# A change to a kernel

A Trainium2 kernel in raw Bass. Each change is traced through the code before it is run; then its result is given, and at the end why.

## The kernel

This version passes the check below. Parts that the changes do not touch are left out, as marked.

~~~python
from contextlib import ExitStack
import concourse.bass as bass
from concourse import mybir
P = 128
F32 = mybir.dt.float32
BF16 = mybir.dt.bfloat16
I32 = mybir.dt.int32
I16 = mybir.dt.int16
ALU = mybir.AluOpType
ACT = mybir.ActivationFunctionType
X = mybir.AxisListType.X
BIG = 1.0e30
# ... lines 13 to 15 left out
SLOPE = 0.2
def graph_layers(nc, x, xT, src, dst, etype, w0, w1, W, WT, attn_src, attn_dst, out):
    N, D = x.shape
    E = src.shape[0]
    R = W.shape[0]
    H, HD = attn_src.shape
    DC = D // P
    NT = -(-N // P) + 1
    NP_ = NT * P
    ET = -(-E // P)
    TAIL = E - (ET - 1) * P
    CHUNKS = 16
    LEN = -(-(ET + NT - 2) // CHUNKS)
    STEPS = CHUNKS * LEN
    BLK = -(-STEPS // P)
    KP = BLK * P
    FULL = (ET - 1) // P
    REST = (ET - 1) - FULL * P
    RH = R * H
    SCAN = LEN * P
    NACC = 4
    assert P == CHUNKS * H and  D == H * HD
    def dram(name, shape, dt):
        return nc.dram_tensor(name, shape, dt, kind="Internal").ap()
    edge_rows_d = dram("edge_rows_d", [KP, 4 * P], F32)
# ... lines 41 to 48 stand in the diff
    carry_d = dram("carry_d", [P, 2], F32)
    with ExitStack() as ctx:
        def sb(name, shape, dt):
            return ctx.enter_context(nc.sbuf_tensor(name, shape, dt))
        def sem(name):
            return ctx.enter_context(nc.semaphore(name))
        nodes = sb("nodes", [P, NT * D], F32)
        region = sb("region", [P, 2 * DC * NP_], F32)
        ZW = STEPS * H
        edge_z = sb("edge_z", [P, ZW], F32)
        dst_t = sb("dst_t", [P, KP], F32)
        type_t = sb("type_t", [P, KP], F32)
        local_t = sb("local_t", [P, KP], F32)
        idx_t = sb("idx_t", [P, KP], I32)
        mask_t = sb("mask_t", [P, KP], F32)
        ident = sb("ident", [P, P], F32)
        iota_row = sb("iota_row", [P, P], F32)
        before = sb("before", [P, P], BF16)
        part = sb("part", [P, 1], F32)
        minus_half = sb("minus_half", [P, 1], F32)
        iota8 = sb("iota8", [P, R], F32)
        idx_slot = sb("idx_slot", [P, 16], I32)
        ps = ctx.enter_context(nc.psum_tensor("ps", [P, 8, 512], F32))
        HALF = DC * NP_
        assert D * NT <= HALF
        def view(base, at, *shape):
            n = 1
            for s in shape:
                n *= s
            v = base[:, at:at + n]
            names = "abcd"[:len(shape)]
            if len(shape) > 1:
                v = v.rearrange(f"p ({' '.join(names)}) -> p {' '.join(names)}",
                                **{k: s for k, s in zip(names, shape)})
            return v
# ... lines 84 to 128 left out
        xs = [view(edge_z, o + DC * P * h, DC, P) for h in range(2)]; o += 2 * DC * P
        sums = [sb("sums0", [P, 4, D], F32)]
        zeros = sums[0][:, :, :].rearrange("p u n -> p (u n)")[:, 0:NZ]
        sums.append(view(edge_z, o, 4, D)); o += 4 * D
        eqj = view(edge_z, o, 2 * P).bitcast(BF16).rearrange("p (u e) -> p u e", u=4); o += 2 * P
        assert o <= ZW
        row16 = [sb(f"row16_{h}", [P, 4, P], I16) for h in range(2)]
        dup = sb("dup", [P, 8], F32)
        dup2 = sb("dup2", [P, 8], F32)
        o = 2 * KP + 2 * DC * D
        parts = [view(edge_z, o + NACC * D * h, NACC, D) for h in range(1)]; o += NACC * D
        parts.append(sums[0])
        o2 = 2 * KP + 2 * DC * D + 512 + 512 + 1024 + 2 * DC * P
# ... lines 142 to 148 stand in the diff
        veps = [sb(f"veps{h}", [P, 1], F32) for h in range(2)]
        agg2 = [sb(f"agg2_{h}", [P, 2], F32) for h in range(2)]
        rstd = [sb(f"rstd{h}", [P, 1], F32) for h in range(2)]
# ... lines 152 to 158 stand in the diff
        bsel = view(region, o, 4, H); o += 4 * H
# ... lines 160 to 167 stand in the diff
        keep = view(region, o, SCAN + 1); o += SCAN + 1
        d_row = view(region, o, P + 1); o += P + 1
        s_row = view(region, o, P); o += P
        run = view(region, o, P); o += P
# ... lines 172 to 175 left out
        d_prev = view(region, o, 1); o += 1
        d_next = view(region, o, 1); o += 1
        k_first = view(region, o, 2); o += 2
        ends = view(region, o, 4); o += 4
# ... lines 180 to 185 stand in the diff
        AW = D + H
        o = 0
        acc = view(region, o, NT * AW); o += NT * AW
        h_slot = view(region, o, 16, D); o += 16 * D
# ... lines 190 to 192 left out
        w_col = view(region, o, 16, H); o += P
        den = [view(region, o + 2 * H * h, 2, H) for h in range(2)]; o += 4 * H
        res = [view(region, o + D * h, D) for h in range(2)]; o += 2 * D
        fin = [view(region, o + D * h, D) for h in range(2)]; o += 2 * D
        assert o <= 2 * HALF
# ... lines 198 to 206 stand in the diff
            den_made rden_made res_made sum_made fstats_made fstats_seen faggr_made fveps_made frstd_made
            fin_made""".split()
# ... lines 209 to 223 stand in the diff
        stored = [sem(f"stored{h}") for h in range(2)]
        h_stored = [sem(f"h_stored{q}") for q in range(4)]
        scattered = [[sem(f"scattered{h}{u}") for u in range(4)] for h in range(2)]
        gath = [sem(f"gath{k}") for k in range(16)]
        block = ctx.enter_context(nc.Block())
        ds = bass.ds
        NQ = STEPS // 4
        ITN = NT // 2
        ITS = LEN
        assert NT % 2 == 0 and NT < ITS
        SU = {}
        def rows_left(eng, h, times):
            if isinstance(times, int) and times <= 0:
                return
            for u in range(4):
                eng.wait_ge(scattered[h][u], 16 * times)
        def read_tiles(eng, at, n):
# ... lines 241 to 246 stand in the diff
            def do(ins):
                n[0] += 1
                ins.then_inc(setup, 1)
                v.wait_ge(setup, n[0])
# ... lines 251 to 253 left out
            v.memset(xT_sb[:, :, N:NP_], 0.0).then_inc(pads_set, 1)
# ... lines 255 to 257 left out
            do(v.tensor_copy(part[:, :], pt_i))
            do(v.tensor_copy(iota8[:, :], it_i[:, 0:R]))
# ... lines 260 to 267 left out
            for b in range(BLK):
                last = v.tensor_scalar(kf[:, b:b + 1], kh[:, 2:3], float(P // CHUNKS * b), None, ALU.add)
            do(last)
            v.wait_ge(edges_in, 16 * 9)
            for a in range(3):
                last = v.tensor_copy(rows_f[:, :, a * P:(a + 1) * P], rows_i[:, a, :, :])
# ... lines 274 to 279 left out
            for b in range(BLK):
                last = v.tensor_scalar(cf[:, b:b + 1], cf[:, b:b + 1], part[:, 0:1], float(P * b), ALU.add, ALU.add)
# ... lines 282 to 299 left out
            for c in range(DC):
                for a in range(2):
                    last = v.tensor_scalar(blk[:, c, a * H + 4 * c:a * H + 4 * c + 4], hsel[:, 0:4],
# ... lines 303 to 306 left out
            for b in range(BLK):
                last = v.tensor_scalar(step_local[:, b, :], step_f[:, b, 0:P], j128[:, b:b + 1], None, ALU.subtract)
# ... lines 309 to 327 left out
            for c in range(DC):
                v.tensor_copy(wab[:, c, 0:RH].rearrange("p (r h) -> p r h", r=R), wps[:, c, :, 0, :])
                last = v.tensor_copy(wab[:, c, RH:2 * RH].rearrange("p (h r) -> p r h", r=R), wps[:, c, :, 1, :])
# ... lines 331 to 338 left out
            def match_sources(it):
                for q in range(4):
# ... lines 341 to 345 left out
                    for u in range(4):
                        last = v.tensor_scalar(eq[h][:, u, :], row16[h][:, u, :], src_t[:, ds(k + u, 1)],
                                               None, ALU.is_equal)
                    last.then_inc(onehots, 1)
                    v.wait_ge(onehots, g + 1)
                    for u in range(4):
                        last = v.tensor_tensor_reduce(out=eqj[:, u, :], in0=eq[h][:, u, :], in1=before[:, :], scale=1.0,
                                                      scalar=0.0, op0=ALU.mult, op1=ALU.add,
                                                      accum_out=dup[:, 4 * h + u:4 * h + u + 1])
                    last.then_inc(eq_used, 1)
                    v.wait_ge(eq_used, g + 3)
                    v.scalar_tensor_tensor(out=dup2[:, 4 * h:4 * h + 4], in0=dup[:, 4 * h:4 * h + 4], scalar=1.0,
                                           in1=trash_t[:, ds(k, 4)], op0=ALU.min,
                                           op1=ALU.mult).then_inc(dup_scaled, 1)
                    v.wait_ge(dup_scaled, g + 1)
                    rows_left(v, h, 2 * it + q // 2 - 1)
                    v.tensor_tensor(idx_slot[:, 4 * q:4 * q + 4], dup2[:, 4 * h:4 * h + 4],
                                    src_t[:, ds(k, 4)], ALU.add).then_inc(slots_ready, 1)
            match_sources(0)
            with v.Fori(1, ITS) as it:
                match_sources(it)
            v.wait_ge(sums_copied, NQ + 2)
            v.wait_ge(x_in, 32)
            for h in range(2):
# ... lines 370 to 379 stand in the diff
                    v.tensor_tensor(tmp[h], ps[:, h, 0:D], tmp[h], ALU.add).then_inc(x0_used, 1)
                for h in range(2):
                    v.wait_ge(x0_used, 2 * it + h + 3)
                    v.scalar_tensor_tensor(out=tmp[h], in0=tmp[h], scalar=0.0, in1=nodes[:, ds((2 * it + h) * D, D)],
                                           op0=ALU.max, op1=ALU.add).then_inc(relu_made, 1)
                for h in range(2):
                    v.wait_ge(relu_made, 2 * it + h + 1)
                    v.bn_stats(stats[h][:, :], tmp[h]).then_inc(stats_made, 1)
                for h in range(2):
                    v.wait_ge(stats_made, 2 * it + h + 1)
                    v.sem_inc(stats_seen, 1)
                    v.bn_aggr(agg2[h][:, :], stats[h][:, :]).then_inc(aggr_made, 1)
                for h in range(2):
                    v.wait_ge(aggr_made, 2 * it + h + 1)
                    v.tensor_scalar(veps[h][:, :], agg2[h][:, 1:2], LN_EPS, None, ALU.add).then_inc(veps_made, 1)
                for h in range(2):
                    v.wait_ge(rstd_made, 2 * it + h + 1)
                    v.wait_ge(xt_ps, 2 * it + h + 1)
# ... lines 398 to 404 stand in the diff
            v.memset(lmax, 0.0).then_inc(keep_made, 1)
            v.wait_ge(first_turned, 1)
            v.tensor_copy(d_first, ps[:, 5, 0:1])
            v.tensor_copy(d_row[:, 0:1], ps[:, 5, 0:1]).then_inc(first_out, 1)
# ... lines 409 to 461 stand in the diff
            v.tensor_tensor(k_first[:, 0:1], d_first, d_prev, ALU.is_equal)
            v.tensor_tensor(k_first[:, 1:2], d_row[:, 0:1], d_next, ALU.is_equal).then_inc(ends_made, 1)
            v.wait_ge(ends_made, 2)
# ... lines 465 to 468 left out
            v.tensor_tensor(ends[:, 1:2], lead[:, P - 1:P], k_first[:, 0:1], ALU.mult)
            v.tensor_tensor(ends[:, 3:4], lead[:, P - 1:P], k_first[:, 1:2], ALU.mult).then_inc(ends_made, 1)
            v.memset(cres[0:H, 0, 0:1], 0.0)
            v.memset(cres[0:H, 1, CHUNKS:CHUNKS + 1], 0.0)
            v.wait_ge(ends_io, 32)
            v.tensor_tensor_scan(cres[0:H, 0, 1:CHUNKS + 1], crow[0:H, :, 1], crow[0:H, :, 0], 0.0, ALU.mult, ALU.max)
# ... lines 475 to 480 stand in the diff
                                 ALU.mult, ALU.max).then_inc(shifted, 1)
            v.wait_ge(shifted, 2)
            v.tensor_tensor(s_T, s_T, fwd, ALU.subtract).then_inc(shifted, 1)
# ... lines 484 to 486 left out
            def add_sums(g, tile):
                for u in range(4):
                    v.wait_ge(segs, 4 * g + u + 9)
                    v.wait_ge(added, 4 * g + u + 4)
                    v.tensor_tensor(acc[:, ds(tile[u] * AW, AW)], ps[:, u, 0:AW], acc[:, ds(tile[u] * AW, AW)],
                                    ALU.add).then_inc(added, 1)
            def weigh(it, q):
# ... lines 494 to 498 left out
                for u in range(4):
                    v.wait_ge(gath[4 * q + u], 16 * (ITS + it + 1))
# ... lines 501 to 551 left out
        def _(sp):
# ... lines 553 to 577 left out
            sp.dma_start(step_rows_d.rearrange("(b p) a e -> p b a e", p=P), step16).then_inc(steps_stored, 16)
# ... lines 579 to 581 left out
            def source_rows(it):
                for q in range(4):
                    sp.wait_ge(eq_used, 4 * it + q + 1)
                    sp.dma_start(row16[q % 2][:, :, :],
                                 step_rows_d[ds(16 * it + 4 * q, 4), 0, :].partition_broadcast(P)).then_inc(row_in[q % 2], 16)
            source_rows(0)
            sp.wait_ge(setup, SU["end"])
# ... lines 589 to 594 left out
            with sp.Fori(1, ITS) as it:
                source_rows(it)
            for h in range(2):
                rows_left(sp, h, 2 * ITS)
            with sp.Fori(0, ITN) as it:
                for h in range(2):
# ... lines 601 to 638 stand in the diff
            sp.wait_ge(ends_made, 3)
            sp.dma_start(ends_d, ends).then_inc(ends_io, 16)
            sp.wait_ge(ends_io, 16)
            sp.dma_start(crow[0:H, :, :], ends_d.rearrange("(c h) f -> h c f", h=H)).then_inc(ends_io, 16)
            sp.wait_ge(ends_made, 4)
            for a in range(2):
                sp.dma_start(carry_d.rearrange("(c h) f -> h f c", h=H)[:, a, :],
                             cres[0:H, a, a:a + CHUNKS], allow_slow_non_contiguous=True).then_inc(carry_io, 16)
            sp.wait_ge(carry_io, 32)
            sp.dma_start(carry, carry_d).then_inc(carry_io, 16)
            with sp.Fori(0, (NT - 2) // 2) as it:
                for h in range(2):
                    sp.wait_ge(fin_made, 2 * it + h + 3)
                    sp.dma_start(out[ds((2 * it + h) * P, P), :], fin[h]).then_inc(stored[h], 16)
            sp.wait_ge(fin_made, NT - 2 + 3)
            sp.dma_start(out[(NT - 2) * P:N, :], fin[0][0:N - (NT - 2) * P, :]).then_inc(stored[0], 16)
            sp.wait_ge(stored[0], 16 * ((NT - 2) // 2 + 2))
            sp.wait_ge(stored[1], 16 * ((NT - 2) // 2 + 1))
        @block.gpsimd
        def _(g):
# ... lines 659 to 668 left out
            def scatter(it):
                for q in range(4):
# ... lines 671 to 673 left out
                    for u in range(4):
                        if not isinstance(it, int) or q:
                            g.wait_ge(scattered[1 - h][u], 16 * (2 * it + (q + 1) // 2))
                        g.sem_inc(pool_turns, 1)
                        g.indirect_dma_start(sums_d[u],
                                             bass.IndirectOffsetOnAxis(ap=idx_slot[:, 4 * q + u:4 * q + u + 1], axis=0),
                                             sums[h][:, u, :], None, bounds_check=node_bound, oob_is_err=True,
                                             compute_op=ALU.add).then_inc(scattered[h][u], 16)
            g.wait_ge(zeroed, 16 * NACC)
            scatter(0)
            with g.Fori(1, ITS) as it:
                scatter(it)
# ... lines 686 to 699 stand in the diff
                    g.sem_inc(pool_turns, 1)
                    for u in range(4):
                        k = 4 * q + u
                        g.indirect_dma_start(a_slot[:, k, :], None, a_rows,
                                             bass.IndirectOffsetOnAxis(ap=idx_slot[:, k:k + 1], axis=0),
                                             bounds_check=row_bound, oob_is_err=True).then_inc(gath[k], 16)
            for q in range(4):
                g.wait_ge(h_stored[q], 16 * (NT + 1))
# ... lines 708 to 714 stand in the diff
                        g.indirect_dma_start(h_slot[:, k, :], None, h_rows,
                                             bass.IndirectOffsetOnAxis(ap=idx_slot[:, k:k + 1], axis=0),
                                             bounds_check=row_bound, oob_is_err=True).then_inc(gath[k], 16)
            with g.Fori(0, ITN) as it:
# ... lines 719 to 722 left out
        def _(a):
# ... lines 724 to 726 left out
            a.sem_inc(y_done, 2)
            with a.Fori(0, ITN) as it:
                for h in range(2):
                    a.wait_ge(y_ps, 2 * it + h + 1)
                    a.copy(xs0[h], xT_sb[:, :, ds((2 * it + h) * P, P)]).then_inc(y_x, 1)
                for h in range(2):
                    a.wait_ge(y_ps, 2 * it + h + 3)
                    a.copy(y_sb[:, ds((2 * it + h) * D, D)], ps[:, h, 0:D]).then_inc(y_done, 1)
            for b in range(BLK):
# ... lines 736 to 740 left out
                a.copy(src_t[:, cols], bank[:, P:2 * P]).then_inc(tables_out, 1)
            a.sem_inc(counts_copied, 2)
            a.sem_inc(sums_copied, 2)
            def copy_sums(it, q):
# ... lines 745 to 747 left out
                a.copy(sums[h][:, :, :],
                       ps[:, 2 + 2 * h:4 + 2 * h, :].rearrange("p b (u n) -> p (b u) n", u=2)).then_inc(sums_copied, 1)
            def evacuate(it):
                for q in range(4):
                    a.wait_ge(counts_made, 4 * it + q + 3)
                    a.wait_ge(sums_made, 4 * it + q + 1)
                    a.copy(counts[q % 2], ps[:, q % 2, :].rearrange("p (u e) -> p u e", u=4)).then_inc(counts_copied, 1)
# ... lines 755 to 757 left out
            a.wait_ge(zeroed, 16 * NACC)
            evacuate(0)
            with a.Fori(1, ITS) as it:
                evacuate(it)
            for h in range(2):
                rows_left(a, h, 2 * ITS)
# ... lines 764 to 811 stand in the diff
            def exponentials(it):
                a.activation(e_row, s_T[:, ds(it * P, P)], ACT.Exp).then_inc(exps, 1)
# ... lines 814 to 821 stand in the diff
                    if q == 0:
                        a.wait_ge(w_ready, it + 1)
                    a.copy(msg[:, 4 * (q % 2):4 * (q % 2) + 4, D:AW], w_col[:, 4 * q:4 * q + 4, :]).then_inc(w_placed, 1)
                    if more and q == 0:
                        exponentials(it + 1)
                    if more:
                        a.wait_ge(msgs, 4 * it + q + 1)
                        indices(it + 1, q)
# ... lines 830 to 832 left out
            for q in range(4):
                indices(0, q)
# ... lines 835 to 840 left out
        def _(t):
            t.wait_ge(setup, SU["firsts"])
            for b in range(BLK):
                mm = t.matmul(ps[:, 4 + b // 4, (b % 4) * P:(b % 4) * P + P], lhsT=cf[:, b:b + 1].to_broadcast([P, P]),
# ... lines 845 to 848 left out
            for fc in range(DC):
                for r in range(R):
                    for c in range(DC):
                        mm = t.matmul(ps[:, 6, fc * 2 * RH + r * 2 * H:fc * 2 * RH + (r + 1) * 2 * H],
# ... lines 853 to 856 left out
            with t.Fori(0, ITN) as it:
                for h in range(2):
                    t.wait_ge(y_x, 2 * it + h + 1)
                    t.wait_ge(y_done, 2 * it + h + 1)
                    for c in range(DC):
                        mm = t.matmul(ps[:, h, 0:D], lhsT=xs0[h][:, c, :], rhs=w1_sb[:, c, :],
# ... lines 863 to 866 left out
            for b in range(BLK):
# ... lines 868 to 870 left out
                for n in range(5):
                    s = step_f[:, b, n * P:(n + 1) * P] if n < 4 else step_local[:, b, :]
                    mm = t.transpose(ps[:, 2 * (b % 2) + n // 4, (n % 4) * P:(n % 4) * P + P], s, ident[:, :])
# ... lines 874 to 879 left out
            def sum_rows(it, q, tile):
# ... lines 881 to 883 left out
                for u in range(4):
                    mm = t.matmul(ps[:, 2 + 2 * h + u // 2, (u % 2) * D:(u % 2) * D + D], lhsT=counts[h][:, u, :],
                                  rhs=y_sb[:, ds(tile[4 * q + u] * D, D)], start=True, stop=True)
                mm.then_inc(sums_made, 1)
            with t.Fori(0, ITS) as it:
                tile = read_tiles(t, 16 * it, 16)
                for q in range(4):
# ... lines 891 to 893 left out
                    for u in range(4):
                        mm = t.matmul(ps[:, h, u * P:(u + 1) * P], lhsT=onehot[h][:, u, :], rhs=eq[h][:, u, :],
                                      start=True, stop=True)
                    mm.then_inc(counts_made, 1)
                    if q:
                        sum_rows(it, q - 1, tile)
                sum_rows(it, 3, tile)
            t.wait_ge(sums_copied, NQ + 2)
# ... lines 902 to 908 stand in the diff
                    for c in range(DC):
# ... lines 910 to 917 stand in the diff
                for h in range(2):
                    t.wait_ge(xts_made, 2 * it + h + 1)
                    t.wait_ge(ab_copied, 2 * it + h + 1)
                    for c in range(DC):
# ... lines 922 to 960 stand in the diff
                if not isinstance(it, int):
                    t.wait_ge(w_ready, it)
                t.transpose(ps[:, 4, 0:P], e_row, ident[:, :]).then_inc(w_turned, 1)
            def sum_edges(it, more):
                for q in range(4):
                    t.wait_ge(w_placed, 4 * it + q + 1)
                    t.wait_ge(msgs, 4 * it + q + 1)
                    for u in range(4):
                        k = 4 * (q % 2) + u
                        t.wait_ge(added, 16 * it + 4 * q + u + 1)
                        t.matmul(ps[:, u, 0:AW], lhsT=sel[:, k, :], rhs=msg[:, k, :],
# ... lines 972 to 999 left out
~~~

## The check

Each version is built for the chip and then run in the instruction-level simulator with its race detector on. The run must end, and the outputs must be finite and agree with the reference within bounds. A version can fail by a data race, a semaphore race, a deadlock, NaN or inf, wrong values, a read of memory that it has not written, or a refusal by the build. The simulator fills memory that was never written with NaN and refuses most reads of bytes that still belong to an earlier tile.

## Change 1, to the kernel above

~~~diff
--- before.py
+++ after.py
@@ -41,8 +41,7 @@
     step_rows_d = dram("step_rows_d", [KP, 2, P], I16)
     step_tile_d = dram("step_tile_d", [KP], I32)
     sums_d = [dram(f"sums_d{u}", [NP_, D], F32) for u in range(NACC)]
-    ab_d = dram("ab_d", [NP_, RH], F32)
-    b_d = dram("b_d", [NP_, RH], F32)
+    a_d = dram("a_d", [NP_, RH], F32)
     h_d = dram("h_d", [NP_, R * D], F32)
     x1T_d = dram("x1T_d", [NP_, DC * P], F32)
     ends_d = dram("ends_d", [P, 4], F32)
@@ -142,7 +141,7 @@
         o = o2
         xn = [view(edge_z, o + D * h, D) for h in range(2)]; o += 2 * D
         xts = [view(edge_z, 0 + DC * P * h, DC, P) for h in range(2)]
-        ab_s = [view(edge_z, 2 * DC * P + 2 * RH * h, 2 * RH) for h in range(2)]
+        a_out = [view(edge_z, 2 * DC * P + RH * h, RH) for h in range(2)]
         assert o <= ZW
         tmp = [view(edge_z, KP + D * h, D) for h in range(2)]
         stats = [sb(f"stats{h}", [P, 6], F32) for h in range(2)]
@@ -152,7 +151,6 @@
         o = 0
         wT_sb = view(region, o, DC, R * D); o += DC * R * D
         h_out = view(region, o, 4, 512); o += 2048
-        b_sb = view(region, o, NT * RH); o += NT * RH
         st = [view(region, o + 4 * P * h, 4, P) for h in range(2)]; o += 8 * P
         prod = view(region, o, 4, H, R); o += 4 * RH
         tmask = view(region, o, 4, R); o += 4 * R
@@ -160,8 +158,8 @@
         zt = view(region, o, 4, H); o += 4 * H
         zl = view(region, o, 4, H); o += 4 * H
         a_slot = view(region, o, 16, H); o += 16 * H
-        x1s = view(region, o, DC, P); o += DC * P
-        zblock = view(region, o, 16, H); o += P
+        x1s = [view(region, o + DC * P * h, DC, P) for h in range(2)]; o += 2 * DC * P
+        zblock = [view(region, o + P * h, 16, H) for h in range(2)]; o += 2 * P
         dblock = view(region, o, CHUNKS, H); o += P
         assert o <= HALF
         o = HALF
@@ -180,6 +178,7 @@
         carry = view(region, o, 2); o += 2
         crow = view(region, o, CHUNKS, 4); o += 4 * CHUNKS
         cres = view(region, o, 2, CHUNKS + 1); o += 2 * (CHUNKS + 1)
+        b_sb = view(region, o, NT * RH); o += NT * RH
         assert o <= 2 * HALF
         fwd = view(region, 0, SCAN)
         s_T = view(edge_z, 0, SCAN)
@@ -198,9 +197,9 @@
         names = """pads_set edges_in weights_in iotas setup rows_stored firsts_made step_rows steps_stored
             tables_ps tables_out local_out wab_ps x_in xT_in nodes_padded y_x y_ps y_done zeroed
             onehots eq_used dup_scaled slots_ready counts_made counts_copied sums_made sums_copied
-            pooled parts_used x0_x x0_ps x0_used relu_made stats_made stats_seen aggr_made veps_made rstd_made
+            halves_made pooled parts_used x0_x x0_ps x0_used relu_made stats_made stats_seen aggr_made veps_made rstd_made
             xn_made x1_kept xt_ps xts_made ab_ps ab_copied
-            tabs_in idx_ready x1s_in h_made h_copied st_built mask_made b_made prod_made bsel_made z_made
+            tabs_in idx_ready h_made h_copied st_built mask_made b_made prod_made bsel_made z_made
             z_sloped scored dblock_made turned block_out keep_made run_made lead_made led_made lmax_made
             blocks_done first_turned first_out ends_made borders_in ends_io carry_io shifted
             exps w_turned w_ready w_placed acc_zero pool_turns msgs segs added
@@ -209,15 +208,16 @@
         (pads_set, edges_in, weights_in, iotas, setup, rows_stored, firsts_made, step_rows, steps_stored,
          tables_ps, tables_out, local_out, wab_ps, x_in, xT_in, nodes_padded, y_x, y_ps, y_done, zeroed,
          onehots, eq_used, dup_scaled, slots_ready, counts_made, counts_copied, sums_made, sums_copied,
-         pooled, parts_used, x0_x, x0_ps, x0_used, relu_made, stats_made, stats_seen, aggr_made, veps_made, rstd_made,
+         halves_made, pooled, parts_used, x0_x, x0_ps, x0_used, relu_made, stats_made, stats_seen, aggr_made, veps_made, rstd_made,
          xn_made, x1_kept, xt_ps, xts_made, ab_ps, ab_copied,
-         tabs_in, idx_ready, x1s_in, h_made, h_copied, st_built, mask_made, b_made, prod_made, bsel_made, z_made,
+         tabs_in, idx_ready, h_made, h_copied, st_built, mask_made, b_made, prod_made, bsel_made, z_made,
          z_sloped, scored, dblock_made, turned, block_out, keep_made, run_made, lead_made, led_made, lmax_made,
          blocks_done, first_turned, first_out, ends_made, borders_in, ends_io, carry_io, shifted,
          exps, w_turned, w_ready, w_placed, acc_zero, pool_turns, msgs, segs, added,
          den_made, rden_made, res_made, sum_made, fstats_made, fstats_seen, faggr_made, fveps_made, frstd_made,
          fin_made) = [sem(n) for n in names]
         row_in = [sem(f"row_in{h}") for h in range(2)]
+        x1s_in = [sem(f"x1s_in{h}") for h in range(2)]
         drow_in = [sem(f"drow_in{h}") for h in range(2)]
         parts_in = [sem(f"parts_in{h}") for h in range(2)]
         node_out = [sem(f"node_out{h}") for h in range(2)]
@@ -241,6 +241,12 @@
             regs = [eng.alloc_register(f"tile{k}_{nc.next_id()}") for k in range(n)]
             eng.load(regs, tile_row[0:1, ds(at, n)])
             return [eng.snap(r, min_val=0, max_val=NT - 1) for r in regs]
+        def in_pairs(eng, first, end, body):
+            with eng.Fori(0, (end - first) // 2) as i:
+                for n in range(first, first + 2):
+                    body(2 * i + n, n % 2, i + n // 2)
+            if (end - first) % 2:
+                body(end - 1, (end - 1) % 2, (end - 1) // 2)
         @block.vector
         def _(v):
             n = [0]
@@ -370,10 +376,16 @@
                 rows_left(v, h, 2 * ITS)
             v.sem_inc(parts_used, 2)
             v.sem_inc(x0_used, 2)
+            v.sem_inc(xn_made, 2)
             with v.Fori(0, ITN) as it:
                 for h in range(2):
+                    v.wait_ge(parts_in[h], 16 * NACC * (it + 1))
+                    v.wait_ge(xn_made, 2 * it + h + 1)
+                    v.tensor_tensor(tmp[h], parts[h][:, 0, :], parts[h][:, 1, :], ALU.add).then_inc(halves_made, 1)
+                for h in range(2):
+                    v.wait_ge(halves_made, 2 * it + h + 1)
                     v.wait_ge(pooled, 2 * it + h + 1)
-                    v.tensor_tensor(tmp[h], parts[h][:, 0, :], parts[h][:, 1, :], ALU.add).then_inc(parts_used, 1)
+                    v.tensor_tensor(tmp[h], tmp[h], parts[h][:, 2, :], ALU.add).then_inc(parts_used, 1)
                 for h in range(2):
                     v.wait_ge(x0_ps, 2 * it + h + 3)
                     v.wait_ge(parts_used, 2 * it + h + 3)
@@ -398,7 +410,7 @@
                     v.wait_ge(x1_kept, 2 * it + h + 1)
                     v.tensor_scalar(xn[h], tmp[h], agg2[h][:, 0:1], rstd[h][:, 0:1], ALU.subtract,
                                     ALU.mult).then_inc(xn_made, 1)
-            v.wait_ge(tabs_in, 32)
+            v.wait_ge(tabs_in, 16)
             v.wait_ge(x1_kept, NT + 2)
             v.memset(run, 0.0)
             v.memset(lead, 1.0)
@@ -409,53 +421,66 @@
             v.sem_inc(st_built, 2)
             v.sem_inc(scored, 4)
             v.sem_inc(blocks_done, 1)
-            def score(it):
-                for q in range(4):
-                    g, h, k = 4 * it + q, q % 2, 16 * it + 4 * q
-                    v.wait_ge(drow_in[h], 16 * (2 * it + q // 2 + 1))
-                    v.wait_ge(b_made, g + 1)
-                    for u in range(4):
-                        last = v.tensor_scalar(st[h][:, u, :], row16[h][:, u, :], part[:, 0:1], None, ALU.is_equal)
-                    last.then_inc(st_built, 1)
-                    v.tensor_tensor(tmask, type_t[:, ds(k, 4)].unsqueeze(2).to_broadcast([P, 4, R]),
-                                    iota8[:, :].unsqueeze(1).to_broadcast([P, 4, R]), ALU.is_equal).then_inc(mask_made, 1)
-                    v.wait_ge(mask_made, g + 1)
-                    v.wait_ge(b_made, g + 3)
-                    v.tensor_tensor(prod, ps[:, h, 0:4 * RH].rearrange("p (u h r) -> p u h r", u=4, h=H),
-                                    tmask.unsqueeze(2).to_broadcast([P, 4, H, R]), ALU.mult).then_inc(prod_made, 1)
-                    v.wait_ge(prod_made, g + 1)
-                    v.tensor_reduce(bsel, prod, X, ALU.add).then_inc(bsel_made, 1)
-                    v.wait_ge(bsel_made, g + 1)
-                    for u in range(4):
-                        v.wait_ge(gath[4 * q + u], 16 * (it + 1))
-                    v.tensor_tensor(zt, a_slot[:, 4 * q:4 * q + 4, :], bsel, ALU.add).then_inc(z_made, 1)
-                    v.wait_ge(z_made, g + 1)
-                    v.scalar_tensor_tensor(out=zl, in0=zt, scalar=SLOPE, in1=zt, op0=ALU.mult,
-                                           op1=ALU.max).then_inc(z_sloped, 1)
-                    v.wait_ge(z_sloped, g + 1)
-                    v.tensor_tensor(zblock[:, 4 * q:4 * q + 4, :], zl,
-                                    mask_t[:, ds(k, 4)].unsqueeze(2).to_broadcast([P, 4, H]),
-                                    ALU.add).then_inc(scored, 1)
-                at = ds(it * P, P)
-                v.wait_ge(block_out, it + 1)
+            def compare(b, q):
+                h = q % 2
+                v.wait_ge(drow_in[h], 16 * (2 * b + q // 2 + 1))
+                v.wait_ge(b_made, 4 * b + q + 1)
+                for u in range(4):
+                    last = v.tensor_scalar(st[h][:, u, :], row16[h][:, u, :], part[:, 0:1], None, ALU.is_equal)
+                last.then_inc(st_built, 1)
+            def score(b, par, q):
+                g, h, k = 4 * b + q, q % 2, 16 * b + 4 * q
+                v.tensor_tensor(tmask, type_t[:, ds(k, 4)].unsqueeze(2).to_broadcast([P, 4, R]),
+                                iota8[:, :].unsqueeze(1).to_broadcast([P, 4, R]), ALU.is_equal).then_inc(mask_made, 1)
+                v.wait_ge(mask_made, g + 1)
+                v.wait_ge(b_made, g + 3)
+                v.tensor_tensor(prod, ps[:, h, 0:4 * RH].rearrange("p (u h r) -> p u h r", u=4, h=H),
+                                tmask.unsqueeze(2).to_broadcast([P, 4, H, R]), ALU.mult).then_inc(prod_made, 1)
+                v.wait_ge(prod_made, g + 1)
+                v.tensor_reduce(bsel, prod, X, ALU.add).then_inc(bsel_made, 1)
+                v.wait_ge(bsel_made, g + 1)
+                for u in range(4):
+                    v.wait_ge(gath[4 * q + u], 16 * (b + 1))
+                v.tensor_tensor(zt, a_slot[:, 4 * q:4 * q + 4, :], bsel, ALU.add).then_inc(z_made, 1)
+                v.wait_ge(z_made, g + 1)
+                v.scalar_tensor_tensor(out=zl, in0=zt, scalar=SLOPE, in1=zt, op0=ALU.mult,
+                                       op1=ALU.max).then_inc(z_sloped, 1)
+                v.wait_ge(z_sloped, g + 1)
+                if q == 0:
+                    v.wait_ge(turned, b + 1)
+                v.tensor_tensor(zblock[par][:, 4 * q:4 * q + 4, :], zl,
+                                mask_t[:, ds(k, 4)].unsqueeze(2).to_broadcast([P, 4, H]),
+                                ALU.add).then_inc(scored, 1)
+            def scan_block(b):
+                at = ds(b * P, P)
+                v.wait_ge(block_out, b + 2)
                 v.tensor_tensor(keep[:, at], d_row[:, 1:P + 1], d_row[:, 0:P], ALU.is_equal).then_inc(keep_made, 1)
-                v.wait_ge(keep_made, it + 2)
+                v.wait_ge(keep_made, b + 2)
                 v.tensor_tensor_scan(run, keep[:, at], s_row, run[:, P - 1:P], ALU.mult, ALU.max).then_inc(run_made, 1)
                 v.tensor_tensor_scan(lead, keep[:, at], keep[:, at], lead[:, P - 1:P], ALU.mult,
                                      ALU.mult).then_inc(lead_made, 1)
                 v.tensor_copy(d_row[:, 0:1], d_row[:, P:P + 1])
-                v.wait_ge(lead_made, it + 1)
+                v.wait_ge(lead_made, b + 1)
                 v.tensor_tensor(led, lead, s_row, ALU.mult).then_inc(led_made, 1)
-                v.wait_ge(led_made, it + 1)
+                v.wait_ge(led_made, b + 1)
                 v.tensor_reduce(lmax[:, 1:2], led, X, ALU.max).then_inc(lmax_made, 1)
-                v.wait_ge(lmax_made, it + 1)
+                v.wait_ge(lmax_made, b + 1)
+                v.wait_ge(run_made, b + 1)
                 v.tensor_tensor(lmax[:, 0:1], lmax[:, 0:1], lmax[:, 1:2], ALU.max).then_inc(blocks_done, 1)
-                v.wait_ge(run_made, it + 1)
+            def score_block(b, par, turn):
+                for q in range(4):
+                    compare(b + (q + 1) // 4, (q + 1) % 4)
+                    score(b, par, q)
+                    if q == 1 and not (isinstance(b, int) and b == 0):
+                        scan_block(b - 1)
+                        v.wait_ge(blocks_done, b + 1)
             v.wait_ge(keep_made, 1)
             v.wait_ge(first_out, 1)
-            with v.Fori(0, ITS) as it:
-                score(it)
-                v.wait_ge(blocks_done, it + 2)
+            compare(0, 0)
+            score_block(0, 0, 0)
+            in_pairs(v, 1, ITS, score_block)
+            scan_block(ITS - 1)
+            v.wait_ge(blocks_done, ITS + 1)
             v.memset(d_prev, -1.0)
             v.memset(d_next, -1.0).then_inc(ends_made, 1)
             v.wait_ge(borders_in, 32)
@@ -475,6 +500,8 @@
             v.tensor_tensor_scan(cres[0:H, 1, 0:CHUNKS][:, ::-1], crow[0:H, :, 3][:, ::-1], crow[0:H, :, 2][:, ::-1],
                                  0.0, ALU.mult, ALU.max).then_inc(ends_made, 1)
             v.wait_ge(carry_io, 48)
+            for q in range(4):
+                v.wait_ge(h_stored[q], 16 * (NT + 1))
             v.tensor_tensor_scan(fwd, keep[:, 0:SCAN], s_T, carry[:, 0:1], ALU.mult, ALU.max).then_inc(shifted, 1)
             v.wait_ge(shifted, 1)
             v.tensor_tensor_scan(fwd[:, ::-1], keep[:, 1:SCAN + 1][:, ::-1], fwd[:, ::-1], carry[:, 1:2],
@@ -601,38 +628,24 @@
                     sp.wait_ge(parts_used, 2 * it + h + 1)
                     for u in range(NACC):
                         sp.dma_start(parts[h][:, u, :], sums_d[u][ds((2 * it + h) * P, P), :]).then_inc(parts_in[h], 16)
-                for h in range(2):
-                    sp.wait_ge(ab_copied, 2 * it + h + 3)
-                    rows = ds((2 * it + h) * P, P)
-                    sp.dma_start(x1T_d[rows, :], xts[h].rearrange("p c n -> p (c n)")).then_inc(node_out[h], 16)
-                    sp.dma_start(ab_d[rows, :], ab_s[h][:, 0:RH]).then_inc(node_out[h], 16)
-                    sp.dma_start(b_d[rows, :], ab_s[h][:, RH:2 * RH]).then_inc(node_out[h], 16)
+            sp.wait_ge(ab_copied, NT + 2)
             for h in range(2):
-                sp.wait_ge(node_out[h], 48 * (ITN + 1))
+                sp.wait_ge(node_out[h], 32 * (ITN + 1))
             sp.dma_start(wT_sb, WT.rearrange("(c p) n -> p c n", p=P)).then_inc(tabs_in, 16)
-            sp.dma_start(b_sb.rearrange("p (t n) -> p t n", n=RH),
-                         b_d.rearrange("(t p) n -> p t n", p=P)).then_inc(tabs_in, 16)
-            for q in range(4):
-                sp.sem_inc(h_stored[q], 16)
-            def store_h(it, q):
-                sp.wait_ge(h_copied, 4 * it + q + 3)
-                sp.dma_start(h_d[ds(it * P, P), 512 * q:512 * q + 512], h_out[:, q, :]).then_inc(h_stored[q], 16)
-            def destination_rows(it, with_h):
-                if with_h:
-                    sp.wait_ge(h_made, 4 * it + 4)
-                    sp.dma_start(x1s.rearrange("p c n -> p (c n)"), x1T_d[ds(it * P, P), :]).then_inc(x1s_in, 16)
-                for q in range(4):
-                    sp.wait_ge(st_built, 4 * it + q + 1)
-                    sp.dma_start(row16[q % 2][:, :, :],
-                                 step_rows_d[ds(16 * it + 4 * q, 4), 1, :].partition_broadcast(P)).then_inc(drow_in[q % 2], 16)
-                    if with_h and q:
-                        store_h(it, q - 1)
-                if with_h:
-                    store_h(it, 3)
-            with sp.Fori(0, NT) as it:
-                destination_rows(it, True)
-            with sp.Fori(NT, ITS) as it:
-                destination_rows(it, False)
+            def destinations(g, h):
+                sp.wait_ge(st_built, g + 1)
+                sp.dma_start(row16[h][:, :, :],
+                             step_rows_d[ds(4 * g, 4), 1, :].partition_broadcast(P)).then_inc(drow_in[h], 16)
+            def with_node_tile(b, par, turn):
+                sp.wait_ge(h_made, 4 * b + 4)
+                sp.dma_start(x1s[par].rearrange("p c n -> p (c n)"), x1T_d[ds(b * P, P), :]).then_inc(x1s_in[par], 16)
+                for q in range(4):
+                    destinations(4 * b + q, q % 2)
+            in_pairs(sp, 0, NT, with_node_tile)
+            with sp.Fori(NT, ITS) as b:
+                for q in range(4):
+                    destinations(4 * b + q, q % 2)
+            destinations(NQ, 0)
             sp.wait_ge(ends_made, 1)
             sp.dma_start(d_prev[H:P, :], d_row[0:P - H, 0:1]).then_inc(borders_in, 16)
             sp.dma_start(d_next[0:P - H, :], d_first[H:P, :]).then_inc(borders_in, 16)
@@ -686,14 +699,13 @@
             with g.Fori(0, ITN) as it:
                 for h in range(2):
                     g.wait_ge(parts_in[h], 16 * NACC * (it + 1))
-                    g.tensor_tensor(parts[h][:, 0:2, :], parts[h][:, 0:2, :], parts[h][:, 2:4, :],
-                                    ALU.add).then_inc(pooled, 1)
+                    g.tensor_tensor(parts[h][:, 2, :], parts[h][:, 2, :], parts[h][:, 3, :], ALU.add).then_inc(pooled, 1)
                 for h in range(2):
                     g.wait_ge(veps_made, 2 * it + h + 1)
                     g.tensor_tensor(rstd[h][:, :], veps[h][:, :], minus_half[:, :], ALU.pow).then_inc(rstd_made, 1)
             for h in range(2):
-                g.wait_ge(node_out[h], 48 * (ITN + 1))
-            a_rows = ab_d.rearrange("n (r h) -> (n r) h", h=H)
+                g.wait_ge(node_out[h], 32 * (ITN + 1))
+            a_rows = a_d.rearrange("n (r h) -> (n r) h", h=H)
             with g.Fori(0, ITS) as it:
                 for q in range(4):
                     g.wait_ge(idx_ready, 4 * it + q + 1)
@@ -708,7 +720,7 @@
             h_rows = h_d.rearrange("n (r w) -> (n r) w", w=D)
             with g.Fori(0, ITS) as it:
                 for q in range(4):
-                    g.wait_ge(idx_ready, NQ + 4 * it + q + 1)
+                    g.wait_ge(idx_ready, NQ + 4 + 4 * it + q + 1)
                     g.sem_inc(pool_turns, 1)
                     for u in range(4):
                         k = 4 * q + u
@@ -764,48 +776,76 @@
             a.sem_inc(ab_copied, 2)
             a.sem_inc(x1_kept, 2)
             for h in range(2):
-                a.sem_inc(node_out[h], 48)
-            with a.Fori(0, ITN) as it:
+                a.sem_inc(node_out[h], 32)
+            def copy_x(it):
                 for h in range(2):
                     a.wait_ge(x0_ps, 2 * it + h + 1)
                     a.copy(xs[h], xT_sb[:, :, ds((2 * it + h) * P, P)]).then_inc(x0_x, 1)
-                for h in range(2):
-                    a.wait_ge(xn_made, 2 * it + h + 1)
+            def copy_nodes(it):
+                for h in range(2):
+                    a.wait_ge(xn_made, 2 * it + h + 3)
                     a.copy(nodes[:, ds((2 * it + h) * D, D)], xn[h]).then_inc(x1_kept, 1)
                 for h in range(2):
                     a.wait_ge(xt_ps, 2 * it + h + 3)
                     a.wait_ge(ab_ps, 2 * it + h + 1)
-                    a.wait_ge(node_out[h], 48 * (it + 1))
+                    a.wait_ge(node_out[h], 32 * (it + 1))
                     a.copy(xts[h], ps[:, 2 + h, 0:DC * P].rearrange("p (c n) -> p c n", c=DC)).then_inc(xts_made, 1)
                 for h in range(2):
+                    rows = ds((2 * it + h) * P, P)
+                    a.wait_ge(xts_made, 2 * it + h + 1)
+                    a.dma_start(x1T_d[rows, :], xts[h].rearrange("p c n -> p (c n)")).then_inc(node_out[h], 16)
                     a.wait_ge(ab_ps, 2 * it + h + 3)
-                    a.copy(ab_s[h], ps[:, 4 + h, 0:2 * RH]).then_inc(ab_copied, 1)
+                    a.copy(b_sb[:, ds((2 * it + h) * RH, RH)], ps[:, 4 + h, RH:2 * RH])
+                    a.copy(a_out[h], ps[:, 4 + h, 0:RH]).then_inc(ab_copied, 1)
+                for h in range(2):
+                    a.wait_ge(ab_copied, 2 * it + h + 3)
+                    a.dma_start(a_d[ds((2 * it + h) * P, P), :], a_out[h]).then_inc(node_out[h], 16)
+            copy_x(0)
+            with a.Fori(0, ITN - 1) as it:
+                copy_x(it + 1)
+                copy_nodes(it)
+            copy_nodes(ITN - 1)
             for h in range(2):
-                a.wait_ge(node_out[h], 48 * (ITN + 1))
-            a.wait_ge(tabs_in, 32)
+                a.wait_ge(node_out[h], 32 * (ITN + 1))
+            a.wait_ge(tabs_in, 16)
             a.sem_inc(h_copied, 2)
-            a.copy(dblock, dst_t[:, 0:CHUNKS].unsqueeze(2).to_broadcast([P, CHUNKS, H])).then_inc(dblock_made, 1)
-            a.wait_ge(first_turned, 1)
-            def tables_of_iteration(it, with_h):
-                for q in range(4):
-                    a.wait_ge(scored, 4 * it + q + 1)
-                    a.copy(idx_slot[:, 4 * q:4 * q + 4], idx_t[:, ds(16 * it + 4 * q, 4)]).then_inc(idx_ready, 1)
-                    if q == 0:
-                        a.copy(dblock, dst_t[:, ds(16 * it, CHUNKS)].unsqueeze(2)
-                               .to_broadcast([P, CHUNKS, H])).then_inc(dblock_made, 1)
-                    if with_h:
-                        a.wait_ge(h_made, 4 * it + q + 5)
-                        a.wait_ge(h_stored[q], 16 * (it + 1))
-                        a.copy(h_out[:, q, :], ps[:, 2 + q % 2, :]).then_inc(h_copied, 1)
-                a.wait_ge(turned, it + 1)
-                a.wait_ge(blocks_done, it + 1)
+            a.sem_inc(block_out, 1)
+            for q in range(4):
+                a.sem_inc(h_stored[q], 16)
+            def indices(it, q):
+                a.copy(idx_slot[:, 4 * q:4 * q + 4], idx_t[:, ds(16 * it + 4 * q, 4)]).then_inc(idx_ready, 1)
+            def destinations(b):
+                a.copy(dblock, dst_t[:, ds(b * CHUNKS, CHUNKS)].unsqueeze(2)
+                       .to_broadcast([P, CHUNKS, H])).then_inc(dblock_made, 1)
+            def copy_block(b):
+                a.wait_ge(turned, b + 3)
+                a.wait_ge(blocks_done, b + 1)
                 a.copy(s_row, ps[:, 4, 0:P])
                 a.copy(d_row[:, 1:P + 1], ps[:, 4, P:2 * P])
-                a.copy(s_T[:, ds(it * P, P)], ps[:, 4, 0:P]).then_inc(block_out, 1)
-            with a.Fori(0, NT) as it:
-                tables_of_iteration(it, True)
-            with a.Fori(NT, ITS) as it:
-                tables_of_iteration(it, False)
+                a.copy(s_T[:, ds(b * P, P)], ps[:, 4, 0:P]).then_inc(block_out, 1)
+            for q in range(4):
+                indices(0, q)
+            destinations(0)
+            a.wait_ge(first_out, 1)
+            def copy_tables(b, with_h):
+                for q in range(4):
+                    if with_h:
+                        a.wait_ge(h_made, 4 * b + q + 9)
+                        a.wait_ge(h_stored[q], 16 * (b + 1))
+                        a.copy(h_out[:, q, :], ps[:, 2 + q % 2, :]).then_inc(h_copied, 1)
+                        a.wait_ge(h_copied, 4 * b + q + 3)
+                        a.dma_start(h_d[ds(b * P, P), 512 * q:512 * q + 512], h_out[:, q, :]).then_inc(h_stored[q], 16)
+                    if q == 0 and not (isinstance(b, int) and b == 0):
+                        copy_block(b - 1)
+                        destinations(b)
+                    a.wait_ge(scored, 4 * b + q + 5)
+                    indices(b + 1, q)
+            copy_tables(0, True)
+            with a.Fori(1, NT) as b:
+                copy_tables(b, True)
+            with a.Fori(NT, ITS) as b:
+                copy_tables(b, False)
+            copy_block(ITS - 1)
             for q in range(4):
                 a.wait_ge(h_stored[q], 16 * (NT + 1))
             a.wait_ge(shifted, 3)
@@ -814,8 +854,6 @@
             def weights(it):
                 a.wait_ge(w_turned, it + 1)
                 a.copy(w_col.rearrange("p k h -> p (k h)"), ps[:, 4, 0:P]).then_inc(w_ready, 1)
-            def indices(it, q):
-                a.copy(idx_slot[:, 4 * q:4 * q + 4], idx_t[:, ds(16 * it + 4 * q, 4)]).then_inc(idx_ready, 1)
             def weights_and_indices(it, more):
                 for q in range(4):
                     a.wait_ge(segs, 16 * it + 4 * q + 4)
@@ -902,7 +940,7 @@
             t.sem_inc(x0_ps, 2)
             t.sem_inc(xt_ps, 2)
             t.sem_inc(ab_ps, 2)
-            with t.Fori(0, ITN) as it:
+            def first_product(it):
                 for h in range(2):
                     t.wait_ge(x0_x, 2 * it + h + 1)
                     t.wait_ge(x0_used, 2 * it + h + 1)
@@ -910,8 +948,9 @@
                         mm = t.matmul(ps[:, h, 0:D], lhsT=xs[h][:, c, :], rhs=w0_sb[:, c, :],
                                       start=(c == 0), stop=(c == DC - 1))
                     mm.then_inc(x0_ps, 1)
-                for h in range(2):
-                    t.wait_ge(xn_made, 2 * it + h + 1)
+            def node_products(it):
+                for h in range(2):
+                    t.wait_ge(xn_made, 2 * it + h + 3)
                     for c in range(DC):
                         mm = t.transpose(ps[:, 2 + h, c * P:(c + 1) * P], xn[h][:, c * P:(c + 1) * P], ident[:, :])
                     mm.then_inc(xt_ps, 1)
@@ -922,39 +961,53 @@
                         mm = t.matmul(ps[:, 4 + h, 0:2 * RH], lhsT=xts[h][:, c, :], rhs=wab[:, c, :],
                                       start=(c == 0), stop=(c == DC - 1))
                     mm.then_inc(ab_ps, 1)
-            def tables_of_iteration(it, with_h):
-                tile = read_tiles(t, 16 * it, 16)
-                for q in range(4):
-                    if with_h:
-                        if q == 0:
-                            t.wait_ge(x1s_in, 16 * (it + 1))
-                        t.wait_ge(h_copied, 4 * it + q + 1)
-                        for c in range(DC):
-                            mm = t.matmul(ps[:, 2 + q % 2, :], lhsT=x1s[:, c, :], rhs=wT_sb[:, c, 512 * q:512 * q + 512],
-                                          start=(c == 0), stop=(c == DC - 1))
-                        mm.then_inc(h_made, 1)
-                    t.wait_ge(st_built, 4 * it + q + 3)
-                    t.wait_ge(scored, 4 * it + q + 3)
-                    for u in range(4):
-                        mm = t.matmul(ps[:, q % 2, u * RH:(u + 1) * RH], lhsT=st[q % 2][:, u, :],
-                                      rhs=b_sb[:, ds(tile[4 * q + u] * RH, RH)], start=True, stop=True)
-                    mm.then_inc(b_made, 1)
-                t.wait_ge(scored, 4 * it + 8)
-                t.wait_ge(dblock_made, it + 2)
-                t.wait_ge(blocks_done, it + 1)
-                t.transpose(ps[:, 4, 0:P], zblock.rearrange("p k h -> p (k h)"), ident[:, :])
-                t.transpose(ps[:, 4, P:2 * P], dblock.rearrange("p c h -> p (c h)"), ident[:, :]).then_inc(turned, 1)
-            t.wait_ge(tabs_in, 32)
+            first_product(0)
+            with t.Fori(0, ITN - 1) as it:
+                first_product(it + 1)
+                node_products(it)
+            node_products(ITN - 1)
+            t.wait_ge(tabs_in, 16)
             t.wait_ge(ab_copied, NT + 2)
             t.wait_ge(dblock_made, 1)
             t.transpose(ps[:, 5, 0:P], dblock.rearrange("p c h -> p (c h)"), ident[:, :]).then_inc(first_turned, 1)
             t.wait_ge(first_out, 1)
             t.sem_inc(b_made, 2)
-            t.sem_inc(h_made, 4)
-            with t.Fori(0, NT) as it:
-                tables_of_iteration(it, True)
-            with t.Fori(NT, ITS) as it:
-                tables_of_iteration(it, False)
+            t.sem_inc(h_made, 8)
+            t.sem_inc(turned, 2)
+            def turn(b, par):
+                t.wait_ge(scored, 4 * b + 8)
+                t.wait_ge(dblock_made, b + 1)
+                t.wait_ge(block_out, b + 1)
+                t.transpose(ps[:, 4, 0:P], zblock[par].rearrange("p k h -> p (k h)"), ident[:, :])
+                t.transpose(ps[:, 4, P:2 * P], dblock.rearrange("p c h -> p (c h)"), ident[:, :]).then_inc(turned, 1)
+            def destination_scores(g, h, tile):
+                t.wait_ge(st_built, g + 3)
+                t.wait_ge(scored, g + 3)
+                for u in range(4):
+                    mm = t.matmul(ps[:, h, u * RH:(u + 1) * RH], lhsT=st[h][:, u, :],
+                                  rhs=b_sb[:, ds(tile[u] * RH, RH)], start=True, stop=True)
+                mm.then_inc(b_made, 1)
+            def tables(b, par, turns, with_h, last=False):
+                tile = read_tiles(t, 16 * b + 4, 12 if last else 16)
+                for q in range(4):
+                    if q == 0 and not (isinstance(b, int) and b == 0):
+                        turn(b - 1, 1 - par)
+                    if not (last and q == 3):
+                        destination_scores(4 * b + q + 1, (q + 1) % 2, tile[4 * q:4 * q + 4])
+                    if with_h:
+                        if q == 0:
+                            t.wait_ge(x1s_in[par], 16 * (turns + 1))
+                        t.wait_ge(h_copied, 4 * b + q + 1)
+                        for c in range(DC):
+                            mm = t.matmul(ps[:, 2 + q % 2, :], lhsT=x1s[par][:, c, :],
+                                          rhs=wT_sb[:, c, 512 * q:512 * q + 512], start=(c == 0), stop=(c == DC - 1))
+                        mm.then_inc(h_made, 1)
+            destination_scores(0, 0, read_tiles(t, 0, 4))
+            tables(0, 0, 0, True)
+            in_pairs(t, 1, NT, lambda b, par, turns: tables(b, par, turns, True))
+            in_pairs(t, NT, ITS - 1, lambda b, par, turns: tables(b, par, turns, False))
+            tables(ITS - 1, (ITS - 1) % 2, 0, False, last=True)
+            turn(ITS - 1, (ITS - 1) % 2)
             t.sem_inc(segs, 8)
             def turn_weights(it):
                 t.wait_ge(exps, it + 1)
~~~

### Trace

1. The diff, hunk by hunk.
 - DRAM: `ab_d` and `b_d` go, `a_d` comes.
 - Views: `a_out` replaces `ab_s`; `x1s` and `zblock` become pairs; `b_sb` moves from the first half of `region` to the end of the second.
 - Semaphores: `halves_made` is new; `x1s_in` becomes a pair.
 - `in_pairs` is added.
 - Vector node phase: `tmp[h]` takes parts 0+1 and then part 2.
 - Vector score phase: `compare`, `score` and `scan_block` are pipelined. `fwd` gains a wait on `h_stored`.
 - Sync: the node stores and h stores leave this queue; one extra `destinations(NQ, 0)` appears.
 - Pool: adds part 3 into part 2; `node_out` is 32 per turn; the `idx_ready` base is NQ+4.
 - Scalar: `copy_x` runs one turn ahead; this engine issues the node and h DMAs; `copy_block` lags by one.
 - Tensor: `first_product` runs ahead; `turn` lags; `destination_scores` runs one step ahead.

2. Sizes. `512 * q` over four q covers R*D = 2048. The layouts agree with H = 8 (P = CHUNKS*H), R = 8, D = 256, DC = 2, RH = 64. First half: 4096+2048+1024+256+32+32+64+128+512+256+128 = 8576 words against HALF = 256·NT. The old layout took 8192+64·NT, so its assert already forced NT ≥ 44, and 8576 ≤ 11264 closes. The second half gains 64·NT and contains left-out lines, so no total can be formed. LEN 50 with NT 48 would leave thousands of words.

3. `in_pairs`. For first=1, n is 1 and 2: parities 1, 0 and turns i, i+1. Block 1 waits `x1s_in[1]` ≥ 16, block 2 waits `x1s_in[0]` ≥ 32. With NT even, the tail is block NT-1, parity 1, turn (NT-1)//2. Sync starts at 0 and writes the same slots. For first=NT the parity begins at 0. Consistent.

4. Node sums. Does Vector overwrite `tmp[h]` too early? `xn_made` starts at 2, and xn of turn it-1 brings it to 2it+h+1, the value waited for. Parts 0 and 1 wait for `parts_in` 64(it+1). Pool touches only slices 2 and 3, so the overlap is disjoint. The second add waits `halves_made` 2it+h+1 and `pooled` 2it+h+1, then signals `parts_used`, after which Sync may reload. All four slices have been read by then. Closed.

5. Node lookahead. `copy_x(1)` waits `x0_ps` ≥ 3+h, so product 0 has finished with xs. `first_product(1)` waits `x0_used` ≥ 3+h, which Vector raises in turn 0 without needing `node_products(0)`. Vector turn 1 waits `xt_ps` ≥ 3+h, supplied by `node_products(0)` right after. The last `node_products(ITN-1)` waits `xn_made` up to NT+2: initial 2 plus NT. No cycle.

6. Node stores. `node_out[h]` starts at 32 and takes two 16s per turn. `xts[h]` is rewritten after 32(it+1), which requires every earlier store in full. The x1T DMA waits `xts_made`; the `a_d` DMA waits `ab_copied` 2it+h+3. Final value 32(ITN+1) is what Sync, Pool and Scalar wait for, so the gathers and x1s loads read landed rows. As the Trainium skill says of DMA completion, only the full count means that all data landed, and only full counts are used.

7. `b_sb` is now written during the node phase. Who else holds those bytes? The two halves carry earlier tables, and `copy_x` still reads `xT_sb` until the last turn. The views of `xT_sb` and `y_sb` are among the left-out lines. If `xT_sb` lay in the second half, b_sb would overwrite later tiles; if `y_sb` does, its last reads are in `sum_rows`, ahead of every node matmul in Tensor order. No printed line shows a conflict. `b_sb` is read after `ab_copied` NT+2; each increment sits on the copy behind the b_sb copy, and the PSUM page calls the Scalar queue strict FIFO.

8. Destination pipeline. `b_made` starts at 2, so it is g+3 once scores g exist. `compare` of g waits g+1: g-2 has been consumed, so `st[h]` is free. `score` waits g+3. Tensor's `destination_scores(g)` waits `st_built` g+3 (compare g done) and `scored` g+3 (`scored` starts at 4, so score g-2 is done and bank h has been read). Sync waits `st_built` g+1, compare g-2, before refilling `row16[h]`. Each counter matches.

9. `turn` and `copy_block`. `turned` starts at 2, `block_out` and `blocks_done` at 1. `turn(b)` waits `scored` 4b+8 (all of block b), `dblock_made` b+1 (destinations 0..b) and `block_out` b+1 (`copy_block(b-1)` has emptied bank 4). `copy_block(b)` waits `turned` b+3 and `blocks_done` b+1, scan b-1 done. `destinations(b)` rewrites dblock after `copy_block(b-1)` saw `turned` b+2. `zblock[par]` at block b waits `turned` b+1, which is turn b-2, the last reader of that slot. Closed.

10. Is there a cycle in a middle block, b = 10? Vector does compare 41, score 40, compare 42, score 41, then `scan_block(9)`, needing `block_out` 11. Scalar gives that in `copy_tables(10)` after `h_made` 49. Tensor reaches that after turn 9, score group 41 and h group 40. Group 41 needs compare 41, already issued, and `scored` 44, block 9 complete. h group 40 needs `h_copied` 41 (copy 38 done) and its x1s. Sync loads that after `h_made` 44, i.e. block 8 complete. Gathers of block 10 need `idx_ready` 41 to 44, raised during `copy_tables(9)`. None of these waits on scan 9, so no deadlock.

11. The first block. `x1s` loads on `h_made` ≥ 4, met by `sem_inc(h_made, 8)`. Compare 0 needs `drow_in[0]` 16 and `b_made` 1. Dblock is copied once, used for the first transpose and again in turn 0. Holds.

12. The last block. `compare(ITS, 0)` waits `drow_in[0]` 16(2·ITS+1), supplied by `destinations(NQ, 0)`, and `b_made` 4·ITS+1 against a final 4·ITS+2. Tensor's last call reads 12 tile words, ending at 16·ITS. `turn(ITS-1)`, `copy_block(ITS-1)` and `scan_block(ITS-1)` each run once. Vector ends at `blocks_done` ITS+1.

13. Overrun. `indices(ITS, q)` reads idx_t columns STEPS to STEPS+15, and `destinations(NQ, 0)` reads four rows from STEPS. Both have KP = BLK·128. They fit unless LEN is a multiple of 8; the sizes are not given. `step_rows_d` is stored over all KP rows; the writer of idx_t is left out. The values only fill an unused slot or st.

14. Index counters. `idx_ready` after the phase is 4+4·ITS = NQ+4, matching the new Pool base. `indices(b+1, q)` waits `scored` 4b+q+5, and that score waited all four gathers, so neither `idx_slot` nor `a_slot` is overwritten in use. The second `indices(0, q)` replaces the spare values before its wait can pass.

15. h tables. Scalar waits `h_made` 4b+q+9 and `h_stored[q]` 16(b+1); its DMA waits `h_copied` 4b+q+3, its own copy. `fwd` overlays wT_sb and h_out, and now waits all four `h_stored` at 16(NT+1). That closes the hazard the lagging stores could have made.

16. Registers. `read_tiles` is traced in more places on Tensor. The Trainium skill does not say how many registers the builder can give, so this remains a risk only.

17. Weighing. No printed line produces a failure. The riskiest new access is the node-phase write of `b_sb`, closed on its reader's side by `t.wait_ge(ab_copied, NT + 2)` but resting on left-out views for the old contents. Next come the overrun at KP and the register count. The forecast is a pass.

Verdict before the run: it passes the check (chance of passing: 74 in 100).

### Result

The version passed the check.

## Why change 1 passed

A near version failed with a data race:

~~~text
RaceCondition: Single-core race (core 0)
WRITE(region) without proper synchronization with prior op READ(region) that updates h_stored0 to 816, but this WRITE only waited on h_stored0 >= 800. The prior op is SDMA packets on HWDGE queue of Activation (qActDynamicHW) engines 0,1,2,3,4,5,6,7,8,9,10,11,12,13,14,15 (#296 on engine 0).
[cut]
~~~

From that version to this one:

~~~diff
--- before.py
+++ after.py
@@ -501,4 +501,6 @@
                                  0.0, ALU.mult, ALU.max).then_inc(ends_made, 1)
             v.wait_ge(carry_io, 48)
+            for q in range(4):
+                v.wait_ge(h_stored[q], 16 * (NT + 1))
             v.tensor_tensor_scan(fwd, keep[:, 0:SCAN], s_T, carry[:, 0:1], ALU.mult, ALU.max).then_inc(shifted, 1)
             v.wait_ge(shifted, 1)
~~~

The easiest place to break is the reuse of `region` under `h_out`. `fwd = view(region, 0, SCAN)` starts over `wT_sb` (4096 words) and runs through `h_out` (2048 words). This holds because `NT < ITS` and the message's 816 = 16 * (NT + 1) gives NT = 50, so SCAN is at least 51 * 128 = 6528.

The change moves the h stores to the Activation queue: `a.dma_start(h_d[...], h_out[:, q, :])`. Scalar waits `h_stored[q]` at 16 * (b + 1) before each copy, which is 800 at b = 49. The last store raises the count to 816. Scalar's own final `h_stored` wait does not gate Vector, and `carry_io` counts Sync's carry transfers and does not cover the h stores on the Activation queue.

The near version lacked Vector's four waits. Its message names exactly this: a WRITE of `region` that knew 800, against an Activation-queue READ that updates `h_stored0` to 816. The write is likely the first `fwd` scan. The added `v.wait_ge(h_stored[q], 16 * (NT + 1))` supplies the missing order.

The rule, that an engine may overwrite a buffer only once it knows the DMA reading it complete, here by that DMA's full count, comes from the message and the DMA page. Before the change Sync issued both the h stores and the later carry DMAs; that shared queue likely satisfied the checker.

The trace in hindsight. The forecast was right. Step 15 decided it: it saw that `fwd` overlays `h_out` and that the wait at 16(NT+1) covers the last stores. Step 17 ranked `b_sb` above this access, though the near run failed on this one. Steps 7 and 13 rested on left-out views, writers or sizes, and step 16 on an unknown register limit; for these shapes the pass settles all three doubts in the checker. The chip was not run.

To carry over. When a DMA that reads a buffer moves to another engine's queue, check that each engine that later writes the aliased bytes knows that DMA complete, as here by a wait for its last full count; the loop's own reuse wait stops one store short.
